# A change to a kernel

A Trainium2 kernel in raw Bass. Each change is traced through the code before it is run; then its result is given, and at the end why.

## The inputs

From the reference program:

~~~python
kernel_name = 'mk_gnn_preln_d1_gnn_r32_9343e1'
~~~

The reference program's inputs, by name, type and shape:

~~~text
x: float32 [3125, 128]
src: int32 [53125]
dst: int32 [53125]
L0_gnn_enc_W: float32 [3, 128, 128]
L0_gnn_enc_b: float32 [3, 128]
L0_gnn_conv_W: float32 [9, 128, 128]
L0_gnn_conv_att_src: float32 [9, 128]
L0_gnn_conv_att_dst: float32 [9, 128]
L0_gnn_conv_b: float32 [9, 128]
L0_gnn_dec_W: float32 [3, 128, 128]
L0_gnn_dec_b: float32 [3, 128]
~~~

## The kernel

This version passes the check below. Parts that the changes do not touch are left out, as marked.

~~~python
import concourse.bass as bass
from concourse import mybir
from collections import namedtuple
from contextlib import ExitStack
F32 = mybir.dt.float32
I32 = mybir.dt.int32
U32 = mybir.dt.uint32
I16 = mybir.dt.int16
BF16 = mybir.dt.bfloat16
ALU = mybir.AluOpType
ACT = mybir.ActivationFunctionType
AX = mybir.AxisListType.X
NODES, FEAT, EDGES, LAYERS = 3125, 128, 53125, 9
SLOPE, LN_EPS, SOFTMAX_EPS = 0.2, 1e-5, 1e-16
LANES = 125
TILES = NODES // LANES
CHUNKS = 5
PER = TILES // CHUNKS
WIDE = PER * LANES
GRAIN = 25
ROWS = EDGES // GRAIN
ROWS_PER_LANE = ROWS // LANES
EDGES_PER_LANE = EDGES // LANES
BLOCK = 20
BLOCKS = -(-NODES // BLOCK)
TURN = 4
LAST_BASE = NODES - BLOCK
LAST_NEW = NODES - BLOCK * (BLOCKS - 1)
HALF = 80
WINDOW = 512
FETCHED = WINDOW - BLOCK
PASSES = WINDOW // 128
CODES = BLOCK * TILES
SHIFT = 12
NOWHERE = (1 << SHIFT) - 1
RING = 4
LEAD = 3
SLOTS = TILES * CHUNKS
TINY = 2.0 ** -64
HUGE = 2.0 ** 64
def gat_program(nc, x, src, dst, enc_W, enc_b, conv_W, att_src, att_dst, conv_b, dec_W, dec_b, out):
    packed_d = nc.dram_tensor("packed_d", [EDGES + FETCHED], I32, kind="Internal").ap()
    firsts_d = nc.dram_tensor("firsts_d", [ROWS], F32, kind="Internal").ap()
    windows_d = nc.dram_tensor("windows_d", [ROWS, FETCHED], I32, kind="Internal").ap()
    counts_d = nc.dram_tensor("counts_d", [LANES, TILES, BLOCKS * BLOCK], F32, kind="Internal").ap()
    overlapping = bass.AP(tensor=packed_d.tensor, offset=0, ap=[[GRAIN, ROWS], [1, FETCHED]])
    top = ExitStack()
    with top:
        def sb(name, shape, dt=F32, stack=top):
            return stack.enter_context(nc.sbuf_tensor(name, shape, dt))
        def sem(name):
            return top.enter_context(nc.semaphore(name))
# ... lines 53 to 56 left out
        psum = top.enter_context(nc.psum_tensor("psum", [128, 8, 512], F32))
# ... lines 58 to 67 left out
def taken(engine, whole, whole_ready, when):
    engine.wait_ge(whole_ready, 1)
    return engine.If(engine.value_load(whole[0:1, 0:1], min_val=0, max_val=1) == when)
def build_counts(nc, src, dst, conv_W, att_src, att_dst, packed_d, firsts_d, windows_d,
                 overlapping, counts, ident, att_cols, whole, whole_ready, psum, sem):
    scope = ExitStack()
    with scope:
        def sb(name, shape, dt=F32, stack=scope):
            return stack.enter_context(nc.sbuf_tensor(name, shape, dt))
# ... lines 77 to 127 left out
        def _(sp):
# ... lines 129 to 140 left out
            sp.wait_ge(firsts_in, 16)
            sp.dma_start(all_firsts[:, :], firsts_d.rearrange("(a j) -> a j", a=1).broadcast_to([HALF, ROWS])).then_inc(firsts_in, 16)
            sp.wait_ge(packed_out, 32)
            sp.dma_start(windows_d[:, :], overlapping).then_inc(windows_out, 16)
        @block.gpsimd
        def _(pool):
            nc.gpsimd.iota(base_i[:, :], [[BLOCK * HALF, 2]], base=0, channel_multiplier=BLOCK).then_inc(pool_setup, 1)
            nc.gpsimd.memset(beyond, NOWHERE << SHIFT).then_inc(pool_setup, 1)
            nc.gpsimd.iota(iota_i[:, :], [[1, CODES]], base=0, channel_multiplier=0,
                           allow_small_or_imprecise_dtypes=True).then_inc(pool_setup, 1)
            nc.gpsimd.iota(lane_numbers[:, :, :], [[1, LANES], [0, PASSES]], base=0, channel_multiplier=0,
                           allow_small_or_imprecise_dtypes=True).then_inc(pool_setup, 1)
            nc.gpsimd.memset(ident[:, :], 0.0).then_inc(pool_setup, 1)
            pool.wait_ge(pool_setup, 5)
# ... lines 155 to 169 left out
        def _(dve):
            done = [0]
            def link(ins):
                done[0] += 1
                ins.then_inc(step, 1)
                dve.wait_ge(step, done[0])
            dve.wait_ge(edges_in, 32)
            nc.vector.tensor_copy(firsts[:, :], edges[:, 1, :].rearrange("p (r g) -> p r g", g=GRAIN)[:, :, 0]).then_inc(firsts_ready, 1)
# ... lines 178 to 188 left out
            nc.vector.tensor_scalar(first_row[:, :], rows_below[:, :], -1.0, 0.0, ALU.add, ALU.max).then_inc(first_row_ready, 1)
            dve.wait_ge(step, done[0])
            nc.vector.memset(product[:, :], 0.0).then_inc(att_step, 1)
            dve.wait_ge(att_step, 1)
# ... lines 193 to 230 left out
            def one_hots(b, odd):
                if not isinstance(b, int) or b > 1:
                    dve.wait_ge(hot_used, PASSES * b - PASSES)
                at = slice(b, b + 1) if isinstance(b, int) else bass.ds(b, 1)
                nc.vector.tensor_tensor(lane_hot[:, odd, :, :], lane_numbers[:, :, :], lane_t[:, at, :].broadcast_to([128, LANES, PASSES]),
                                        ALU.is_equal).then_inc(hot_ready, 1)
                for j in range(PASSES):
                    nc.vector.tensor_scalar(code_hot[:, odd, j, :], iota_i[:, :], code_t[:, j, at], None, ALU.is_equal).then_inc(hot_ready, 1)
            for b in range(TURN):
                one_hots(b, b % 2)
# ... lines 241 to 246 left out
        def _(pe):
            pe.wait_ge(pool_setup, 6)
            for n, part in enumerate((lane_f, code_f)):
                pe.wait_ge(split_ready, n + 1)
                for j in range(PASSES):
                    for k in range(2):
                        at = WINDOW * k + 128 * j
                        last = nc.tensor.transpose(psum[:, 2 * n + j // 2, 256 * (j % 2) + HALF * k:256 * (j % 2) + HALF * (k + 1)],
                                                   part[:, at:at + 128], ident[0:HALF, 0:HALF])
                last.then_inc(turned, 1)
            pe.wait_ge(held_ready, 1)
            nc.tensor.matmul(psum[0:1, 6, 0:2], ones[:, :], held[:, :], start=True, stop=True).then_inc(held_summed, 1)
            def count(b, odd):
                for j in range(PASSES):
                    pe.wait_ge(hot_ready, (PASSES + 1) * b + j + 2)
                    last = nc.tensor.matmul(psum[0:LANES, 4 + odd, 0:CODES], lane_hot[:, odd, :, j], code_hot[:, odd, j, :],
                                            start=j == 0, stop=j == PASSES - 1)
                    last.then_inc(hot_used, 1)
            count(0, 0)
            count(1, 1)
# ... lines 267 to 273 left out
        def _(act):
            for n, part in enumerate((lane_t, code_t)):
                act.wait_ge(turned, n + 1)
                columns_first = part[:, :, :].rearrange("p c j -> p j c") if part is lane_t else part[:, :, :]
                nc.scalar.activation(columns_first.rearrange("p (a b) c -> p a b c", a=2),
                                     psum[:, 2 * n:2 * n + 2, :].rearrange("p a (b c) -> p a b c", b=2)[:, :, :, 0:2 * HALF],
                                     ACT.Copy).then_inc(turned_copied, 1)
            def store(bank, at, first_dst, dsts, number):
                act.wait_ge(hot_used, number * PASSES)
                nc.scalar.activation(counts[:, :, at].rearrange("p t i -> p i t"),
                                     psum[0:LANES, bank, first_dst * TILES:(first_dst + dsts) * TILES].rearrange("p (i t) -> p i t", t=TILES),
                                     ACT.Copy, scale=2.0, bias=-1.0).then_inc(block_stored, 1)
# ... lines 286 to 289 left out
def build_counts_of_any(nc, src, dst, counts_d, whole, whole_ready, psum, sem):
    scope = ExitStack()
    with scope:
        def sb(name, shape, dt=F32):
            return scope.enter_context(nc.sbuf_tensor("any_" + name, shape, dt))
        COLUMNS = EDGES_PER_LANE + TILES
# ... lines 296 to 316 left out
        def _(sp):
            with taken(sp, whole, whole_ready, 0):
                sp.dma_start(dst_i[:, 0:EDGES_PER_LANE], dst.rearrange("(p j) -> p j", p=LANES)).then_inc(edges_in, 16)
                sp.dma_start(src_i[:, 0:EDGES_PER_LANE], src.rearrange("(p j) -> p j", p=LANES)).then_inc(edges_in, 16)
                with sp.Fori(0, BLOCKS) as b:
                    sp.wait_ge(block_copied, b + 1)
                    sp.dma_start(counts_d[:, :, bass.ds(BLOCK * b, BLOCK)], block_counts[:, :, :]).then_inc(block_stored, 16)
                sp.wait_ge(block_stored, 16 * BLOCKS)
        @block.gpsimd
        def _(pool):
            with taken(pool, whole, whole_ready, 0):
                for ends in (src_i, dst_i):
                    nc.gpsimd.iota(ends[:, EDGES_PER_LANE:COLUMNS], [[LANES, TILES]], base=0, channel_multiplier=1).then_inc(loops_set, 1)
                nc.gpsimd.iota(iota_i[:, :], [[1, CODES]], base=0, channel_multiplier=0,
                               allow_small_or_imprecise_dtypes=True).then_inc(loops_set, 1)
        @block.vector
        def _(dve):
            with taken(dve, whole, whole_ready, 0):
                done = [0]
                def link(ins):
                    done[0] += 1
                    ins.then_inc(step, 1)
                    dve.wait_ge(step, done[0])
                dve.wait_ge(edges_in, 32)
                dve.wait_ge(loops_set, 3)
# ... lines 342 to 350 left out
                def one_hots(j):
                    at = slice(j, j + 1) if isinstance(j, int) else bass.ds(j, 1)
                    nc.vector.tensor_scalar(lane_hot[:, :], iota_i[:, 0:LANES], lane_f[:, at], None, ALU.is_equal).then_inc(hot_ready, 1)
                    nc.vector.tensor_scalar(code_hot[:, :], iota_i[:, :], code_f[:, at], None, ALU.is_equal).then_inc(hot_ready, 1)
                def one_block(b):
                    if not isinstance(b, int):
                        dve.wait_ge(hot_used, COLUMNS * b)
                        nc.vector.tensor_scalar(code_f[:, :], code_f[:, :], float(CODES), None, ALU.subtract).then_inc(step, 1)
                        dve.wait_ge(step, b + done[0])
                    one_hots(0)
                    with dve.Fori(1, COLUMNS) as j:
                        dve.wait_ge(hot_used, COLUMNS * b + j)
                        one_hots(j)
                one_block(0)
# ... lines 365 to 367 left out
        def _(pe):
            def add_column(b, j):
                pe.wait_ge(hot_ready, 2 * (COLUMNS * b + j) + 2)
                fixed = isinstance(j, int)
                nc.tensor.matmul(psum[0:LANES, 4, 0:CODES], lane_hot[:, :], code_hot[:, :], start=fixed and j == 0,
                                 stop=fixed and j > 0, skip_group_check=True).then_inc(hot_used, 1)
            def one_block(b):
                if not isinstance(b, int):
                    pe.wait_ge(block_copied, b)
                add_column(b, 0)
                with pe.Fori(1, COLUMNS - 1) as j:
                    add_column(b, j)
                add_column(b, COLUMNS - 1)
# ... lines 381 to 385 left out
        def _(act):
            def one_block(b):
                act.wait_ge(hot_used, COLUMNS * b + COLUMNS)
                if not isinstance(b, int):
                    act.wait_ge(block_stored, 16 * b)
                nc.scalar.activation(block_counts[:, :, :].rearrange("p t i -> p i t"),
                                     psum[0:LANES, 4, 0:CODES].rearrange("p (i t) -> p i t", t=TILES),
                                     ACT.Copy, scale=2.0, bias=-1.0).then_inc(block_copied, 1)
            with taken(act, whole, whole_ready, 0):
                one_block(0)
                with act.Fori(1, BLOCKS) as b:
                    one_block(b)
def network(nc, x, enc_W, enc_b, conv_W, conv_b, dec_W, dec_b, out, counts, counts_d, ident, att_cols,
            whole, whole_ready, psum, sem):
    scope = ExitStack()
    with scope:
        streamed = counts is None
        when = 0 if streamed else 1
        def sb(name, shape, dt=F32):
            return scope.enter_context(nc.sbuf_tensor("any_" + name if streamed else name, shape, dt))
# ... lines 406 to 415 left out
        feat_major = sb("feat_major", [128, WIDE])
# ... lines 417 to 432 left out
        dec_w = spare[:, 0:3 * FEAT].rearrange("p (k n) -> p k n", k=3)
        x_chunk = spare[0:LANES, 384:384 + PER * FEAT]
        result = spare[0:LANES, 1024:1024 + PER * FEAT]
        dec_row = spare[0:1, 1664:1664 + FEAT]
        one_row = spare[0:1, 1800:1800 + LANES]
        if streamed:
            max_tile = sb("max_tile", [LANES, WIDE])
# ... lines 440 to 444 left out
        weights_in = sem("layer_weights_in")
        dec_in = sem("dec_in")
        x_again = sem("x_again")
        stored = sem("stored")
        ones_set = sem("ones_set")
        ln_step = sem("ln_step")
        variance_ready = sem("variance_ready")
        root_ready = sem("root_ready")
        nodes_ready = sem("nodes_ready")
        nodes_turned = sem("nodes_turned")
        feats_ready = sem("feats_ready")
        dense_ready = sem("dense_ready")
        dense_copied = sem("dense_copied")
        hidden_mm = sem("hidden_mm")
        hidden_ready = sem("hidden_ready")
        al_ready = sem("al_ready")
        al_scaled = sem("al_scaled")
        maxed = [sem("maxed_even"), sem("maxed_odd")]
        largest_turned = sem("largest_turned")
        col_step = sem("col_step")
        col_done = sem("col_done")
        cols_ready = sem("cols_ready")
        rows_spread = sem("rows_spread")
        rows_ready = sem("rows_ready")
        distance_ready = sem("distance_ready")
        exponent_ready = sem("exponent_ready")
        clamped = sem("clamped")
        exp_ready = sem("exp_ready")
        weight_ready = sem("weight_ready")
        tile_used = sem("tile_used")
        denom_step = sem("denom_step")
        denom_ready = sem("denom_ready")
        sigmoid_ready = sem("sigmoid_ready")
        result_ready = sem("result_ready")
        block = scope.enter_context(nc.Block())
        SUMS, FINISH, START = 0, 4, 5
        PER_BANK = 512 // LANES
        def piece(bank, i, n=LANES):
            return psum[0:n, bank + i // PER_BANK, LANES * (i % PER_BANK):LANES * (i % PER_BANK) + LANES]
        def sums(even_odd, i, a=0, b=FEAT + 1):
            at = (FEAT + 1) * (i % 3)
            return psum[0:LANES, SUMS + 2 * even_odd + i // 3, at + a:at + b]
        def fresh(second, i, a, b):
            n = 3 - i
            return psum[0:LANES, FINISH + 2 * second + i, 0:n * (FEAT + 2)].rearrange("p (t f) -> p t f", f=FEAT + 2)[:, :, a:b]
        HELD_BACK = PER
        EARLY = TILES - HELD_BACK
        def maxima(ahead, c, first=0, end=TILES):
            return [(ahead, c, t) for t in range(first, end)]
        def in_slots(last_layer):
            own = maxima(0, 1, EARLY) + maxima(0, 2) + maxima(0, 3) + maxima(0, 4)
            done = TILES * (CHUNKS - 1) - 10
            slots = [[] for _ in range(SLOTS)]
            for k, m in enumerate(own):
                slots[k * done // len(own)].append(m)
            if not last_layer:
                for k, m in enumerate(maxima(1, 0, 0, EARLY)):
                    slots[done + k * (SLOTS - 1 - done) // EARLY].append(m)
            return slots
        AT_END = [maxima(1, 1, 0, 2), maxima(1, 1, 2, 11), maxima(1, 0, EARLY), maxima(1, 1, 11, 14), maxima(1, 1, 14, EARLY)]
        BEFORE_LAYERS = [m for c in range(CHUNKS) for to in (0, 1) for m in maxima(0, to, PER * c, PER * c + PER) if (to, c) != (1, CHUNKS - 1)]
        DENOMINATORS, ADD_X = 0, 15
        NEXT_PE, NEXT_ACT = (6, 9), (1, 2, 3, 4, 5, 7, 8, 10, 11, 13)
        DECODER_PE, DECODER_ACT = (4, 7, 10, 13), (1, 1, 2, 2, 3, 5, 5, 8, 8, 11, 11, 14, 14)
        TURN_MAX, COLUMNS, SPREAD, ROWS = 15, 16, 18, TILES - 1 - LEAD
        ENCODER = sorted(((c, stage) for c in range(CHUNKS) for stage in range(5)), key=lambda cs: (2 * cs[0] + cs[1], cs[0]))
        def dense_number(c, stage):
            return [cs for cs in ENCODER if 1 <= cs[1] <= 3].index((c, stage))
        def maxed_at(l, m):
            ahead, c, t = m
            k = following(l) if ahead else l
            return maxed[parity(k, c)], TILES * alike_before(k, c) + t + 1
        node_rows = lambda c: slice(c * WIDE, (c + 1) * WIDE)
        @block.sync
        def _(sp):
            with taken(sp, whole, whole_ready, when):
                for c in range(CHUNKS):
                    sp.dma_start(x_all[:, PER * c:PER * (c + 1), :],
                                 x[node_rows(c), :].rearrange("(t p) f -> p t f", p=LANES)).then_inc(x_in[c], 16)
                sp.dma_start(enc_w, enc_W.rearrange("k i n -> i k n")).then_inc(consts_in, 16)
                sp.dma_start(enc_bias[:, :], enc_b.rearrange("k f -> f k"), allow_slow_non_contiguous=True).then_inc(consts_in, 16)
                sp.dma_start(dec_bias[:, :], dec_b.rearrange("k f -> f k"), allow_slow_non_contiguous=True).then_inc(consts_in, 16)
                sp.dma_start(conv_bias[:, :], conv_b.rearrange("k f -> f k"), allow_slow_non_contiguous=True).then_inc(consts_in, 16)
                def load_tile(tile, loaded, used, count, c, t):
                    sp.wait_ge(used, count)
                    sp.dma_start(tile[:, :], counts_d[:, t, chunk_columns(c)]).then_inc(loaded, 16)
                def load_maxima(l, these, before):
                    for m in these:
                        used, count = maxed_at(l, before) if before else (ones_set, 1)
                        load_tile(max_tile, max_tile_in, used, count, m[1], m[2])
                        before = m
                    return before
                def stream_layer(l):
                    last_layer = isinstance(l.number, int)
                    before = (0, 1, EARLY - 1)
                    for slot, these in enumerate(in_slots(last_layer)):
                        before = load_maxima(l, these, before)
                        load_tile(weigh_tile, weigh_tile_in, tile_used, TILES + SLOTS * l.number + slot, *divmod(slot, TILES))
                        if last_layer and slot % TILES == TILES - 1:
                            c = slot // TILES
                            if c:
                                store_result(c - 1)
                            load_x(c)
                    if not last_layer:
                        load_maxima(l, sum(AT_END, []), before)
                def load_weights(k):
                    at = slice(k, k + 1) if isinstance(k, int) else bass.ds(k, 1)
                    sp.dma_start(weights[:, 0:FEAT], conv_W[at, :, :].rearrange("l k n -> (l k) n")).then_inc(weights_in, 16)
                    sp.dma_start(weights[:, FEAT:FEAT + 2], att_cols[:, at, :].rearrange("p l a -> p (l a)")).then_inc(weights_in, 16)
                def load_x(c):
                    sp.dma_start(x_chunk.rearrange("p (t f) -> p t f", f=FEAT),
                                 x[node_rows(c), :].rearrange("(t p) f -> p t f", p=LANES)).then_inc(x_again, 16)
                def store_result(c):
                    sp.wait_ge(result_ready, c + 1)
                    sp.dma_start(out[node_rows(c), :].rearrange("(t p) f -> p t f", p=LANES),
                                 result.rearrange("p (t f) -> p t f", f=FEAT)).then_inc(stored, 16)
                load_weights(0)
                if streamed:
                    load_maxima(FIRST, BEFORE_LAYERS, None)
                with sp.Fori(0, LAYERS // 2) as pair:
                    for second in range(2):
                        l = Layer(2 * pair + second, second, pair)
                        sp.wait_ge(hidden_mm, CHUNKS * l.number + CHUNKS)
                        load_weights(l.number + 1)
                        if streamed:
                            stream_layer(l)
                sp.wait_ge(tile_used, SLOTS * (LAYERS - 1) + TILES)
                sp.wait_ge(hidden_ready, CHUNKS * LAYERS)
                sp.dma_start(dec_w, dec_W.rearrange("k i n -> i k n")).then_inc(dec_in, 16)
                sp.dma_start(dec_row, dec_b[2:3, :]).then_inc(dec_in, 16)
                if streamed:
                    stream_layer(LAST)
# ... lines 577 to 584 left out
        def _(pool):
            with taken(pool, whole, whole_ready, when):
                nc.gpsimd.memset(hidden[:, 0, :, FEAT:FEAT + 1], 1.0).then_inc(ones_set, 1)
                nc.gpsimd.memset(hidden[:, 1, :, FEAT:FEAT + 1], 1.0).then_inc(ones_set, 1)
                pool.wait_ge(tile_used, SLOTS * (LAYERS - 1) + TILES)
                nc.gpsimd.memset(one_row, 1.0).then_inc(ones_set, 1)
        @block.vector
        def _(dve):
            with taken(dve, whole, whole_ready, when):
                ln = [0]
                def link(ins):
                    ln[0] += 1
                    ins.then_inc(ln_step, 1)
                    dve.wait_ge(ln_step, ln[0])
# ... lines 599 to 613 left out
                def normalise(c):
                    if c > 1:
                        dve.wait_ge(nodes_turned, c - 1)
                    for i in range(PER):
                        t = PER * c + i
                        last = nc.vector.tensor_scalar(nodes[c % 2][:, i, :], x_all[:, t, :], moments[:, t, 0:1],
                                                       spread[:, 1, t:t + 1], ALU.subtract, ALU.mult)
                    last.then_inc(nodes_ready, 1)
                maxima_taken = [0]
                def take_max(l, m, layers_before=None):
# ... lines 624 to 628 left out
                    if t % PER == 0:
                        dve.wait_ge(al_scaled, CHUNKS * k.number + t // PER + 1)
                    if streamed:
                        number = maxima_taken[0] if first_of_all else len(BEFORE_LAYERS) + SLOTS * l.number + maxima_taken[0]
                        dve.wait_ge(max_tile_in, 16 * number + 16)
                    maxima_taken[0] += 1
                    code = max_tile[:, :] if streamed else counts[:, t, chunk_columns(c)]
# ... lines 636 to 639 left out
                    else:
                        dve.wait_ge(done, count - 1)
                        ins = nc.vector.scalar_tensor_tensor(out=own, in0=code, scalar=al_s, in1=own, op0=ALU.min, op1=ALU.max)
                    ins.then_inc(done, 1)
                def columns(l, c):
                    g = step_number(l, c)
# ... lines 646 to 664 left out
                def exponent(l, c, t):
                    g = step_number(l, c)
                    if t == 0:
                        dve.wait_ge(rows_ready, g + 1)
                    dve.wait_ge(distance_ready, TILES * g + t + 1)
                    slot = ring[0:LANES, (TILES * c + t) % RING, :]
                    nc.vector.scalar_tensor_tensor(out=slot, in0=bent_row[:, parity(l, c), :], scalar=al_fifth[:, l.second, t:t + 1],
                                                   in1=slot, op0=ALU.subtract, op1=ALU.min).then_inc(exponent_ready, 1)
                def weigh(l, c, t):
                    g = step_number(l, c)
                    dve.wait_ge(exp_ready, TILES * g + t + 1)
                    slot = ring[0:LANES, (TILES * c + t) % RING, :]
                    if streamed:
                        dve.wait_ge(weigh_tile_in, 16 * (TILES * g + t) + 16)
                    code = weigh_tile[:, :] if streamed else counts[:, t, chunk_columns(c)]
                    nc.vector.scalar_tensor_tensor(out=slot, in0=code, scalar=1.0, in1=slot,
                                                   op0=ALU.add, op1=ALU.mult).then_inc(weight_ready, 1)
                def denominators(l, c):
                    g = step_number(l, c)
                    dve.wait_ge(tile_used, TILES * g + 2 * TILES)
                    dve.wait_ge(nodes_ready, g + CHUNKS)
                    for b, n in ((0, 3), (1, 2)):
                        last = nc.vector.tensor_scalar(
                            denom[:, 3 * b:3 * b + n],
                            psum[0:LANES, SUMS + 2 * parity(l, c) + b, 0:n * (FEAT + 1)].rearrange("p (i f) -> p i f", f=FEAT + 1)[:, :, FEAT],
                            2 * SOFTMAX_EPS, None, ALU.add)
                    last.then_inc(denom_step, 1)
                    dve.wait_ge(denom_step, g + 1)
                    nc.vector.reciprocal(denom[:, :], denom[:, :]).then_inc(denom_ready, 1)
                def add_x(c):
                    dve.wait_ge(sigmoid_ready, c + 1)
                    dve.wait_ge(x_again, 16 * c + 16)
                    nc.vector.tensor_tensor(result, result, x_chunk, ALU.add).then_inc(result_ready, 1)
                def layer(l):
                    last_layer = isinstance(l.number, int)
                    maxima_taken[0] = 0
                    exponent(l, 0, 0)
                    exponent(l, 0, 1)
                    for slot, these in enumerate(in_slots(last_layer)):
                        c, t = divmod(slot, TILES)
                        for m in these:
                            take_max(l, m, True)
                        weigh(l, c, t)
                        if slot + 2 < SLOTS:
                            exponent(l, *divmod(slot + 2, TILES))
                        if c and t == DENOMINATORS:
                            denominators(l, c - 1)
                        if c < CHUNKS - 1 and t == COLUMNS:
                            columns(l, c + 1)
                        if last_layer and c and t == ADD_X:
                            add_x(c - 1)
                    if last_layer:
                        denominators(l, CHUNKS - 1)
                        add_x(CHUNKS - 1)
                        return
                    for n, these in enumerate(AT_END):
                        for m in these:
                            take_max(l, m, True)
                        if n == 0:
                            denominators(l, CHUNKS - 1)
                        if n == 3:
                            columns(following(l), 0)
                normalise(0)
                normalise(1)
                for c in range(CHUNKS):
                    if c + 2 < CHUNKS:
                        normalise(c + 2)
                    for m in BEFORE_LAYERS:
                        if m[2] // PER == c:
                            take_max(FIRST, m)
                columns(FIRST, 0)
                with dve.Fori(0, LAYERS // 2) as pair:
                    for second in range(2):
                        layer(Layer(2 * pair + second, second, pair))
                layer(LAST)
        @block.tensor
        def _(pe):
            with taken(pe, whole, whole_ready, when):
                def turn_nodes(f, rows_read=None, second=0):
                    pe.wait_ge(nodes_ready, f + 1)
                    if rows_read is not None:
                        pe.wait_ge(rows_ready, rows_read)
                    for i in range(PER):
                        last = nc.tensor.transpose(piece(FINISH + 2 * second, i, 128), nodes[second][:, i, :], ident[0:LANES, 0:LANES])
                    last.then_inc(nodes_turned, 1)
                def dense(w, copied, second=0):
                    copied()
                    bank, x_t = FINISH + 2 * second, feats[second]
                    nc.tensor.matmul(psum[:, bank, 0:4 * LANES], w, x_t[:, 0:4 * LANES], start=True, stop=True)
                    nc.tensor.matmul(psum[:, bank + 1, 0:LANES], w, x_t[:, 4 * LANES:WIDE], start=True, stop=True).then_inc(dense_ready, 1)
                def make_hidden(f, k, first, frees_ring=False, second=0):
                    if first:
                        pe.wait_ge(weights_in, 32 * k + 32)
                    for i in range(PER):
                        at = (FEAT + 2) * (i % 3)
                        last = nc.tensor.matmul(psum[0:LANES, FINISH + 2 * second + i // 3, at:at + FEAT + 2],
                                                feats[second][:, LANES * i:LANES * (i + 1)],
                                                weights[:, :], start=True, stop=True)
                        if i == 0 and frees_ring:
                            last.then_inc(tile_used, TILES // CHUNKS)
                    last.then_inc(hidden_mm, 1)
                pe.wait_ge(consts_in, 64)
                for c, stage in ENCODER:
                    if stage == 0:
                        if c > 1:
                            pe.wait_ge(hidden_ready, c - 1)
                        turn_nodes(c, second=c % 2)
                    elif stage == 1:
                        dense(enc_w[:, 0, :], lambda: pe.wait_ge(feats_ready, c + 1), c % 2)
                    elif stage < 4:
                        dense(enc_w[:, stage - 1, :], lambda: pe.wait_ge(dense_copied, dense_number(c, stage - 1) + 1), c % 2)
                    else:
                        pe.wait_ge(dense_copied, dense_number(c, 3) + 1)
                        make_hidden(c, 0, c == 0, frees_ring=True, second=c % 2)
                def turn_largest(l, c):
                    g = step_number(l, c)
                    pe.wait_ge(*maxed_at(l, (0, c, TILES - 1)))
                    if not (isinstance(g, int) and g == 0):
                        pe.wait_ge(rows_ready, g)
                    if isinstance(l.number, int) and l.number == LAYERS - 1:
                        if c > 1:
                            pe.wait_ge(sigmoid_ready, c - 1)
                        pe.wait_ge(hidden_ready, CHUNKS * LAYERS)
                    else:
                        pe.wait_ge(hidden_ready, CHUNKS * (l.number + 1) + max(c - 1, 0))
                    for i in range(PER):
                        last = nc.tensor.transpose(piece(START, i), largest[:, parity(l, c), LANES * i:LANES * (i + 1)], ident[0:LANES, 0:LANES])
                    last.then_inc(largest_turned, 1)
                def spread_rows(l, c):
                    g = step_number(l, c)
                    pe.wait_ge(cols_ready, g + 1)
                    for q in range(2 * PER):
                        last = nc.tensor.transpose(piece(START, q), row_cols[:, q // PER, q % PER:q % PER + 1].broadcast_to([LANES, LANES]),
                                                   ident[0:LANES, 0:LANES])
                        if q % PER_BANK == PER_BANK - 1 or q == 2 * PER - 1:
                            last.then_inc(rows_spread, 1)
                def add_tile(l, c, t):
                    g = step_number(l, c)
                    pe.wait_ge(weight_ready, TILES * g + t + 1)
                    if t == 0:
                        pe.wait_ge(nodes_ready, g + CHUNKS - 1)
                    for i in range(PER):
                        last = nc.tensor.matmul(sums(parity(l, c), i), ring[0:LANES, (TILES * c + t) % RING, LANES * i:LANES * (i + 1)],
                                                hidden[0:LANES, l.second, t, :], start=t == 0 and i % 3 == 0, stop=t == TILES - 1,
                                                skip_group_check=True)
                    last.then_inc(tile_used, 1)
                def rows_used(l, c):
                    return step_number(l, min(c + 1, CHUNKS - 1)) + 1
                def finish_next(l, c):
                    f = step_number(following(l), c)
                    yield lambda: turn_nodes(f, rows_used(l, c))
                    def hid():
                        pe.wait_ge(feats_ready, f + 1)
                        make_hidden(f, l.number + 1, c == 0)
                    yield hid
                def finish_decoder(c):
                    f = LAYERS * CHUNKS + c
                    yield lambda: turn_nodes(f, rows_used(LAST, c))
                    def first():
                        pe.wait_ge(dec_in, 32)
                        dense(dec_w[:, 0, :], lambda: pe.wait_ge(feats_ready, f + 1))
                    yield first
                    yield lambda: dense(dec_w[:, 1, :], lambda: pe.wait_ge(dense_copied, 3 * CHUNKS + 2 * c + 1))
                    def logits():
                        pe.wait_ge(dense_copied, 3 * CHUNKS + 2 * c + 2)
                        pe.wait_ge(ones_set, 3)
                        for i in range(PER):
                            at = psum[0:LANES, FINISH + i // 4, FEAT * (i % 4):FEAT * (i % 4 + 1)]
                            nc.tensor.matmul(at, feat_major[:, LANES * i:LANES * (i + 1)], dec_w[:, 2, :], start=i % 4 == 0, stop=False,
                                             skip_group_check=True)
                            last = nc.tensor.matmul(at, one_row, dec_row, start=False, stop=True, skip_group_check=True)
                        last.then_inc(hidden_mm, 1)
                    yield logits
                def layer(l):
                    last_layer = isinstance(l.number, int)
                    finish = lambda c: list(finish_decoder(c) if last_layer else finish_next(l, c))
                    for slot in range(SLOTS):
                        c, t = divmod(slot, TILES)
                        if t == 0:
                            parts = finish(c - 1) if c else []
                        if parts and t in (DECODER_PE if last_layer else NEXT_PE):
                            parts.pop(0)()
                        if c < CHUNKS - 1 and t == TURN_MAX:
                            turn_largest(l, c + 1)
                        if c < CHUNKS - 1 and t == SPREAD:
                            spread_rows(l, c + 1)
                        add_tile(l, c, t)
                    for part in finish(CHUNKS - 1):
                        part()
                    if not last_layer:
                        turn_largest(following(l), 0)
                        spread_rows(following(l), 0)
                pe.wait_ge(ones_set, 2)
                turn_largest(FIRST, 0)
                spread_rows(FIRST, 0)
                with pe.Fori(0, LAYERS // 2) as pair:
                    for second in range(2):
                        layer(Layer(2 * pair + second, second, pair))
                layer(LAST)
        @block.scalar
        def _(act):
            with taken(act, whole, whole_ready, when):
                def copy_features(func, bias, copied, second):
                    bank = FINISH + 2 * second
                    nc.scalar.activation(feats[second][:, 0:4 * LANES], psum[:, bank, 0:4 * LANES], func, bias=bias)
                    yield
                    nc.scalar.activation(feats[second][:, 4 * LANES:WIDE], psum[:, bank + 1, 0:LANES], func, bias=bias).then_inc(copied, 1)
                    yield
                def copy_feats(f, bias, second=0):
                    act.wait_ge(nodes_turned, f + 1)
                    yield from copy_features(ACT.Relu, bias, feats_ready, second)
                def copy_dense(number, func, bias, second=0):
                    act.wait_ge(dense_ready, number + 1)
                    yield from copy_features(func, bias, dense_copied, second)
                def copy_hidden(k, c, second=0):
                    f = step_number(k, c)
                    al_k, tiny_k, minus_k, fifth_k = (a[:, k.second] for a in (al, al_tiny, al_minus, al_fifth))
                    hidden_k = hidden[0:LANES, k.second]
                    act.wait_ge(hidden_mm, f + 1)
                    for i, n in ((0, 3), (1, 2)):
                        tiles = slice(PER * c + 3 * i, PER * c + 3 * i + n)
                        nc.scalar.activation(al_k[:, tiles, :], fresh(second, i, FEAT, FEAT + 2), ACT.Copy).then_inc(al_ready, 1)
                    own = slice(PER * c, PER * (c + 1))
                    act.wait_ge(al_ready, 2 * f + 2)
                    nc.scalar.mul(tiny_k[:, own], al_k[:, own, 0], TINY)
                    nc.scalar.mul(minus_k[:, own], al_k[:, own, 0], -1.0)
                    nc.scalar.mul(fifth_k[:, own], al_k[:, own, 0], SLOPE).then_inc(al_scaled, 1)
                    yield
                    nc.scalar.activation(hidden_k[:, PER * c:PER * c + 3, 0:FEAT], fresh(second, 0, 0, FEAT), ACT.Copy)
                    yield
                    nc.scalar.activation(hidden_k[:, PER * c + 3:PER * (c + 1), 0:FEAT], fresh(second, 1, 0, FEAT), ACT.Copy).then_inc(hidden_ready, 1)
                    yield
                def run(parts):
                    for _ in parts:
                        pass
                act.wait_ge(consts_in, 64)
                act.wait_ge(variance_ready, 1)
                nc.scalar.activation(spread[:, 1, :], spread[:, 0, :], ACT.Sqrt).then_inc(root_ready, 1)
                for c, stage in ENCODER:
                    if stage == 0:
                        run(copy_feats(c, 0.0, c % 2))
                    elif stage < 4:
                        run(copy_dense(dense_number(c, stage), ACT.Relu if stage < 3 else ACT.Identity,
                                       enc_bias[:, stage - 1:stage], c % 2))
                    else:
                        run(copy_hidden(FIRST, c, c % 2))
                def copy_rows(l, c):
                    g = step_number(l, c)
                    if not (isinstance(g, int) and g == 0):
                        act.wait_ge(distance_ready, TILES * g)
                    bent = bent_row[:, parity(l, c), :]
# ... lines 916 to 921 left out
                    last = nc.scalar.activation(bent[:, 3 * LANES:WIDE], psum[0:LANES, START + 2, 0:2 * LANES], ACT.Copy)
                    last.then_inc(rows_ready, 1)
                def distance(l, c, t):
                    slot = TILES * c + t
                    act.wait_ge(tile_used, TILES + SLOTS * l.number + max(slot - RING + 1, 0))
                    if t == 0:
                        act.wait_ge(rows_ready, step_number(l, c) + 1)
                    nc.scalar.activation(ring[0:LANES, (TILES * c + t) % RING, :], top_row[:, :], ACT.Identity,
                                         bias=al_minus[:, l.second, t:t + 1]).then_inc(distance_ready, 1)
                def clamp(l, c, t):
                    g = step_number(l, c)
                    act.wait_ge(exponent_ready, TILES * g + t + 1)
                    slot = ring[0:LANES, (TILES * c + t) % RING, :]
                    nc.scalar.activation(slot, slot, ACT.Relu).then_inc(clamped, 1)
                def exp(l, c, t):
                    g = step_number(l, c)
                    act.wait_ge(clamped, TILES * g + t + 1)
                    slot = ring[0:LANES, (TILES * c + t) % RING, :]
                    nc.scalar.activation(slot, slot, ACT.Exp, scale=-1.0).then_inc(exp_ready, 1)
                def divide(l, c):
                    g = step_number(l, c)
                    act.wait_ge(denom_ready, g + 1)
                    act.wait_ge(nodes_turned, g + CHUNKS)
                    for i in range(PER):
                        last = nc.scalar.activation(node_major[:, i, :], sums(parity(l, c), i, 0, FEAT), ACT.Copy, scale=denom[:, i:i + 1])
                        if i < PER - 1:
                            yield
                    last.then_inc(nodes_ready, 1)
                    yield
                def finish_next(l, c):
                    yield from divide(l, c)
                    yield from copy_feats(step_number(following(l), c), conv_bias[:, bass.ds(l.number, 1)])
                    yield from copy_hidden(following(l), c)
                def finish_decoder(c):
                    yield from divide(LAST, c)
                    yield from copy_feats(LAYERS * CHUNKS + c, conv_bias[:, LAYERS - 1:LAYERS])
                    for k in range(2):
                        yield from copy_dense(3 * CHUNKS + 2 * c + k, ACT.Relu, dec_bias[:, k:k + 1])
                    act.wait_ge(hidden_mm, LAYERS * CHUNKS + c + 1)
                    act.wait_ge(dec_in, 32)
                    if c:
                        act.wait_ge(stored, 16 * c)
                    nc.scalar.activation(result[:, 0:4 * FEAT], psum[0:LANES, FINISH, 0:4 * FEAT], ACT.Sigmoid)
                    yield
                    nc.scalar.activation(result[:, 4 * FEAT:5 * FEAT], psum[0:LANES, FINISH + 1, 0:FEAT], ACT.Sigmoid).then_inc(sigmoid_ready, 1)
                    yield
                def layer(l):
                    last_layer = isinstance(l.number, int)
                    finish = lambda c: finish_decoder(c) if last_layer else finish_next(l, c)
                    for slot in range(LEAD):
                        distance(l, *divmod(slot, TILES))
                    clamp(l, 0, 0)
                    for slot in range(SLOTS):
                        c, t = divmod(slot, TILES)
                        exp(l, c, t)
                        if slot + 1 < SLOTS:
                            clamp(l, *divmod(slot + 1, TILES))
                        if slot + LEAD < SLOTS:
                            distance(l, *divmod(slot + LEAD, TILES))
                        if c and t == 0:
                            parts = finish(c - 1)
                        if c:
                            for _ in range((DECODER_ACT if last_layer else NEXT_ACT).count(t)):
                                next(parts)
                        if c < CHUNKS - 1 and t == ROWS:
                            copy_rows(l, c + 1)
                    run(finish(CHUNKS - 1))
                    if not last_layer:
                        copy_rows(following(l), 0)
# ... lines 991 to 996 left out
FIRST, LAST = Layer(0, 0, 0), Layer(LAYERS - 1, 0, LAYERS // 2)
def following(l):
    return Layer(l.number + 1, 1 - l.second, l.pair + l.second)
def step_number(l, c):
    return CHUNKS * l.number + c
def parity(l, c):
    return (CHUNKS * l.second + c) % 2
def alike_before(l, c):
    return CHUNKS * l.pair + (CHUNKS * l.second + c) // 2
def tile_range(c):
    return slice(PER * c, PER * (c + 1))
def chunk_columns(c):
    return slice(WIDE * c, WIDE * (c + 1))
_INS = ["x", "src", "dst", "L0_gnn_enc_W", "L0_gnn_enc_b", "L0_gnn_conv_W", "L0_gnn_conv_att_src",
        "L0_gnn_conv_att_dst", "L0_gnn_conv_b", "L0_gnn_dec_W", "L0_gnn_dec_b"]
def kernel(**inputs):
# ... lines 1013 to 1018 left out
    for name in _INS:
        a = _np.ascontiguousarray(inputs[name])
        arrays[f"in_{name}"] = a
        args.append(nc.dram_tensor(f"in_{name}", a.shape, _mybir.dt.from_np(a.dtype), kind="ExternalInput").ap())
    args.append(nc.dram_tensor("out_0", (NODES, FEAT), F32, kind="ExternalOutput").ap())
# ... lines 1024 to 1028 left out
~~~

## The check

Each version is built for the chip and then run in the instruction-level simulator with its race detector on. The run must end, and the outputs must be finite and agree with the reference within bounds. A version can fail by a data race, a semaphore race, a deadlock, NaN or inf, wrong values, a read of memory that it has not written, or a refusal by the build. The simulator fills memory that was never written with NaN and refuses most reads of bytes that still belong to an earlier tile.

## Change 1, to the kernel above

~~~diff
--- before.py
+++ after.py
@@ -493,20 +493,20 @@
             return [(ahead, c, t) for t in range(first, end)]
         def in_slots(last_layer):
             own = maxima(0, 1, EARLY) + maxima(0, 2) + maxima(0, 3) + maxima(0, 4)
-            done = TILES * (CHUNKS - 1) - 10
+            done = TILES * (CHUNKS - 1) - 9
             slots = [[] for _ in range(SLOTS)]
             for k, m in enumerate(own):
                 slots[k * done // len(own)].append(m)
             if not last_layer:
                 for k, m in enumerate(maxima(1, 0, 0, EARLY)):
-                    slots[done + k * (SLOTS - 1 - done) // EARLY].append(m)
+                    slots[done + 2 + k * (SLOTS - 3 - done) // EARLY].append(m)
             return slots
         AT_END = [maxima(1, 1, 0, 2), maxima(1, 1, 2, 11), maxima(1, 0, EARLY), maxima(1, 1, 11, 14), maxima(1, 1, 14, EARLY)]
-        BEFORE_LAYERS = [m for c in range(CHUNKS) for to in (0, 1) for m in maxima(0, to, PER * c, PER * c + PER) if (to, c) != (1, CHUNKS - 1)]
+        BEFORE_LAYERS = [(0, to, t) for t in range(TILES) for to in (0, 1) if to == 0 or t < EARLY]
         DENOMINATORS, ADD_X = 0, 15
-        NEXT_PE, NEXT_ACT = (6, 9), (1, 2, 3, 4, 5, 7, 8, 10, 11, 13)
+        NEXT_PE, NEXT_ACT = (6, 9, 10, 11, 12, 13), (1, 2, 3, 4, 5, 7, 8, 14, 15, 16)
         DECODER_PE, DECODER_ACT = (4, 7, 10, 13), (1, 1, 2, 2, 3, 5, 5, 8, 8, 11, 11, 14, 14)
-        TURN_MAX, COLUMNS, SPREAD, ROWS = 15, 16, 18, TILES - 1 - LEAD
+        TURN_MAX, COLUMNS, SPREAD, ROWS = 15, 16, (17, 18, 19), TILES - 1 - LEAD
         ENCODER = sorted(((c, stage) for c in range(CHUNKS) for stage in range(5)), key=lambda cs: (2 * cs[0] + cs[1], cs[0]))
         def dense_number(c, stage):
             return [cs for cs in ENCODER if 1 <= cs[1] <= 3].index((c, stage))
@@ -762,7 +762,13 @@
                                                 weights[:, :], start=True, stop=True)
                         if i == 0 and frees_ring:
                             last.then_inc(tile_used, TILES // CHUNKS)
+                        if i < PER - 1:
+                            yield
                     last.then_inc(hidden_mm, 1)
+                    yield
+                def run(parts):
+                    for _ in parts:
+                        pass
                 pe.wait_ge(consts_in, 64)
                 for c, stage in ENCODER:
                     if stage == 0:
@@ -775,7 +781,7 @@
                         dense(enc_w[:, stage - 1, :], lambda: pe.wait_ge(dense_copied, dense_number(c, stage - 1) + 1), c % 2)
                     else:
                         pe.wait_ge(dense_copied, dense_number(c, 3) + 1)
-                        make_hidden(c, 0, c == 0, frees_ring=True, second=c % 2)
+                        run(make_hidden(c, 0, c == 0, frees_ring=True, second=c % 2))
                 def turn_largest(l, c):
                     g = step_number(l, c)
                     pe.wait_ge(*maxed_at(l, (0, c, TILES - 1)))
@@ -798,6 +804,7 @@
                                                    ident[0:LANES, 0:LANES])
                         if q % PER_BANK == PER_BANK - 1 or q == 2 * PER - 1:
                             last.then_inc(rows_spread, 1)
+                            yield
                 def add_tile(l, c, t):
                     g = step_number(l, c)
                     pe.wait_ge(weight_ready, TILES * g + t + 1)
@@ -812,51 +819,50 @@
                     return step_number(l, min(c + 1, CHUNKS - 1)) + 1
                 def finish_next(l, c):
                     f = step_number(following(l), c)
-                    yield lambda: turn_nodes(f, rows_used(l, c))
-                    def hid():
-                        pe.wait_ge(feats_ready, f + 1)
-                        make_hidden(f, l.number + 1, c == 0)
-                    yield hid
+                    turn_nodes(f, rows_used(l, c))
+                    yield
+                    pe.wait_ge(feats_ready, f + 1)
+                    yield from make_hidden(f, l.number + 1, c == 0)
                 def finish_decoder(c):
                     f = LAYERS * CHUNKS + c
-                    yield lambda: turn_nodes(f, rows_used(LAST, c))
-                    def first():
-                        pe.wait_ge(dec_in, 32)
-                        dense(dec_w[:, 0, :], lambda: pe.wait_ge(feats_ready, f + 1))
-                    yield first
-                    yield lambda: dense(dec_w[:, 1, :], lambda: pe.wait_ge(dense_copied, 3 * CHUNKS + 2 * c + 1))
-                    def logits():
-                        pe.wait_ge(dense_copied, 3 * CHUNKS + 2 * c + 2)
-                        pe.wait_ge(ones_set, 3)
-                        for i in range(PER):
-                            at = psum[0:LANES, FINISH + i // 4, FEAT * (i % 4):FEAT * (i % 4 + 1)]
-                            nc.tensor.matmul(at, feat_major[:, LANES * i:LANES * (i + 1)], dec_w[:, 2, :], start=i % 4 == 0, stop=False,
-                                             skip_group_check=True)
-                            last = nc.tensor.matmul(at, one_row, dec_row, start=False, stop=True, skip_group_check=True)
-                        last.then_inc(hidden_mm, 1)
-                    yield logits
+                    turn_nodes(f, rows_used(LAST, c))
+                    yield
+                    pe.wait_ge(dec_in, 32)
+                    dense(dec_w[:, 0, :], lambda: pe.wait_ge(feats_ready, f + 1))
+                    yield
+                    dense(dec_w[:, 1, :], lambda: pe.wait_ge(dense_copied, 3 * CHUNKS + 2 * c + 1))
+                    yield
+                    pe.wait_ge(dense_copied, 3 * CHUNKS + 2 * c + 2)
+                    pe.wait_ge(ones_set, 3)
+                    for i in range(PER):
+                        at = psum[0:LANES, FINISH + i // 4, FEAT * (i % 4):FEAT * (i % 4 + 1)]
+                        nc.tensor.matmul(at, feat_major[:, LANES * i:LANES * (i + 1)], dec_w[:, 2, :], start=i % 4 == 0, stop=False,
+                                         skip_group_check=True)
+                        last = nc.tensor.matmul(at, one_row, dec_row, start=False, stop=True, skip_group_check=True)
+                    last.then_inc(hidden_mm, 1)
+                    yield
                 def layer(l):
                     last_layer = isinstance(l.number, int)
-                    finish = lambda c: list(finish_decoder(c) if last_layer else finish_next(l, c))
+                    finish = lambda c: finish_decoder(c) if last_layer else finish_next(l, c)
                     for slot in range(SLOTS):
                         c, t = divmod(slot, TILES)
-                        if t == 0:
-                            parts = finish(c - 1) if c else []
-                        if parts and t in (DECODER_PE if last_layer else NEXT_PE):
-                            parts.pop(0)()
+                        if c and t == 0:
+                            parts = finish(c - 1)
+                        if c and t in (DECODER_PE if last_layer else NEXT_PE):
+                            next(parts)
                         if c < CHUNKS - 1 and t == TURN_MAX:
                             turn_largest(l, c + 1)
-                        if c < CHUNKS - 1 and t == SPREAD:
-                            spread_rows(l, c + 1)
+                            spreading = spread_rows(l, c + 1)
+                        if c < CHUNKS - 1 and t in SPREAD:
+                            next(spreading)
                         add_tile(l, c, t)
-                    for part in finish(CHUNKS - 1):
-                        part()
+                    run(finish(CHUNKS - 1))
                     if not last_layer:
                         turn_largest(following(l), 0)
-                        spread_rows(following(l), 0)
+                        run(spread_rows(following(l), 0))
                 pe.wait_ge(ones_set, 2)
                 turn_largest(FIRST, 0)
-                spread_rows(FIRST, 0)
+                run(spread_rows(FIRST, 0))
                 with pe.Fori(0, LAYERS // 2) as pair:
                     for second in range(2):
                         layer(Layer(2 * pair + second, second, pair))
~~~

### Trace

**Step 1. The diff, hunk by hunk.**
- `in_slots`: `done` goes from 90 to 91. The ahead maxima are placed at `done + 2 + k * (SLOTS - 3 - done) // EARLY`. This touches `largest`, `maxed`, and the waits on `al_scaled`.
- `BEFORE_LAYERS`: the same kind of tuples, now ordered by `t`.
- `NEXT_PE` has six entries. The last three entries of `NEXT_ACT` become 14, 15, 16. `SPREAD` becomes (17, 18, 19).
- `make_hidden` becomes a generator, and a `run` helper is added on the tensor side. In the layers it touches banks 4 and 5 and `hidden_mm`.
- The encoder call is wrapped in `run`.
- `spread_rows` yields after each bank; banks 5 to 7, `rows_spread`.
- `finish_next`, `finish_decoder` and `layer` are driven by `next`, with the same waits and increments.

**Step 2. Maxima within a layer.** PER = 5, TILES = 25, SLOTS = 125, EARLY = 20. `own` has 5 + 75 = 80 entries at `k * 91 // 80`.
- First: k = 0 is slot 0. Middle: k = 54, the last of chunk 3, is slot 61. Last: k = 79 is slot 89.
- `turn_largest` for chunks 2, 3 and 4 stands at tensor slots 40, 65 and 90, so each chunk's last maximum precedes its turn in the vector order.
- The ahead maxima run from slot 93 to 93 + 19·31//20 = 122, inside the 125 lists. Their bank of `largest` was last turned for chunk 3 at slot 65.

The opening lines of `take_max` are left out, so its own wait for reuse is not seen. The printed placement gives no trouble.

**Step 3. Does an ahead maximum wait too early on `al_scaled`?** The entry t = 15 falls at slot 93 + 15·31//20 = 116 and needs next-layer chunk 3. Its `fifth_k` write belongs to the eighth part, now at scalar slot 114. At that slot the scalar engine asks for `exponent_ready` of tile 115, issued by the vector engine in slot 113, and for tiles through 113. None of these needs vector slot 116, so this placement by itself adds no cycle.

**Step 4. `BEFORE_LAYERS`.** The new list has 25 + 20 = 45 entries, as before. The vector loop filters by `m[2] // PER == c`, and the list is ascending in `t`, so the vector order equals the sync queue's load order. The tail is still chunk 0, t = 20 to 24.

**Step 5. Generator part counts.**
- `make_hidden` yields four times in the loop and once after, so five. With `turn_nodes` that is six, equal to the length of `NEXT_PE`.
- `spread_rows` has ten transposes with yields at q = 3, 7, 9: three, matching `SPREAD`.
- `finish_decoder` yields four times, for four `DECODER_PE` entries.
- `run(...)` wraps the encoder call, the final chunk and both complete spreads, so no body is left unexecuted.

`next` therefore never runs off the end.

**Step 6. When is the last hidden matmul, against its reader?** The last part runs at t = 13 and increments `hidden_mm`. The scalar part that waits `act.wait_ge(hidden_mm, f + 1)` is the eighth. `divide` yields five times, `copy_feats` twice, `copy_hidden` three times: ten in all. In `NEXT_ACT` the eighth is t = 14, the ninth t = 15, the tenth t = 16. The tensor engine's t = 9 part waits on `feats_ready`, set by the seventh scalar part at t = 8. The scalar slot 8 needs tiles through 7 only. This handshake holds.

**Step 7. Does bank 5 stay ordered?** FINISH is 4 and START is 5, so the hidden matmuls for i = 3, 4 and `turn_largest` share bank 5. The guard is in `turn_largest`: `pe.wait_ge(hidden_ready, CHUNKS * (l.number + 1) + max(c - 1, 0))`. The PSUM page of the Trainium skill counts a write against a read by another engine in one bank and quadrant as a collision, so this wait is needed. It closes the collision question, but it raises another: can it be met at t = 15, when `hidden_ready` is now incremented by the tenth part at t = 16?

**Step 8. First trip where it matters: l = 0, chunk 0.** `turn_largest(l, 1)` at slot 15 asks for 5·1 + 0 = 5. The encoder's five `copy_hidden` calls give 5, so it passes. No `parts` exist in chunk 0.

**Step 9. Chunk 1, slot 40 (t = 15).** The tensor engine calls `turn_largest(l, 2)` before `add_tile(l, 1, 15)`. It asks for `hidden_ready` ≥ 5 + 1 = 6. The value is 5, and the sixth increment is on the second hidden copy, the tenth part, in scalar slot 41.

Scalar slot 41 executes in this order:
- `exp` of tile 41 and `clamp` of tile 42. The latter needs `exponent` of 42, which the vector engine issues in slot 40 after weighing tile 40. That is reachable.
- `distance(l, *divmod(44, TILES))`, whose line is `act.wait_ge(tile_used, TILES + SLOTS * l.number + max(slot - RING + 1, 0))`. With slot 44 and RING 4 it asks for 25 + 0 + 41 = 66.
- Only then `next(parts)`, the tenth part.

`tile_used` starts at 25 from the encoder (five increments of 5) and rises by one per `add_tile`. With the tensor engine standing before tile 40, tiles 0 to 39 are done: 25 + 40 = 65. The value 66 needs `add_tile` of slot 40, which follows `turn_largest` in tensor program order.

**Step 10. Can anything break the cycle?** The tensor engine waits for the sixth `hidden_ready`; the scalar engine stands at the wait for the 66th `tile_used` ahead of the instruction that would give it. The only other increments of `tile_used` are the encoder's, already counted, and `hidden_ready` has no other printed increment. Both waits are in-order commands of their own engine's block, so nothing later can pass them. The counts are independent of timing. In the printed starting version the tenth part was at t = 13, where `distance` of slot 41 asked for tiles through 37, so the wait at slot 40 could be met.

**Step 11. Remaining places.** `SPREAD` at 17 follows `columns` at vector slot 16; the body of `columns` is partly left out. Chunk 0 would meet that order before the cycle, and the printed lines show no obstacle. The sums in banks 0 to 3 are not touched by the interleaved hidden matmuls. The last layer's `DECODER_ACT` is unchanged.

**Step 12. Weighing.** The cycle at slot 40 of the first layer is certain on every schedule and uses only printed lines. No printed line shows an earlier race or wrong value. `streamed` or not, both variants run these same tensor and scalar lines. The forecast is that the run stops with the tensor engine on `hidden_ready` and the scalar engine on `tile_used`.

Verdict before the run: it deadlocks (chance of passing: 3 in 100).

### Result

The version deadlocked.

~~~text
DeadlockException: Deadlock detected!
simulate(): machine quiescent with 20 timeline(s) still parked — deadlock:
  core 0 I-13034: parked on SemWait { wait: SyncWait { sync_type: semaphore, id: 142, ant_name: Some("hidden_ready"), wait_mode: sem_ge_reg, wait_value: None, wait_reg: Some("PE_tmp_13031") }, receive_overhead_ns: 29 }
  core 0 I-19914: parked on SemWait { wait: SyncWait { sync_type: semaphore, id: 158, ant_name: Some("tile_used"), wait_mode: sem_ge_reg, wait_value: None, wait_reg: Some("Activation_tmp_19911") }, receive_overhead_ns: 8 }
  core 0 I-2462: parked on SemWait { wait: SyncWait { sync_type: semaphore, id: 147, ant_name: Some("largest_turned"), wait_mode: sem_ge_reg, wait_value: None, wait_reg: Some("DVE_tmp_2459") }, receive_overhead_ns: 7 }
  core 0 I-70622: parked on SemWait { wait: SyncWait { sync_type: semaphore, id: 141, ant_name: Some("hidden_mm"), wait_mode: sem_ge_reg, wait_value: None, wait_reg: Some("SP_tmp_706") }, receive_overhead_ns: 0 }
[cut]
~~~

## Trying a fix

Step 9 found it: `PE_tmp_13031` parks on `hidden_ready`, `Activation_tmp_19911` on `tile_used`; the cut message prints no counts. `TURN_MAX` must be at least the last entry of `NEXT_ACT`, 16. Moving it keeps the new spreading of parts.

~~~diff
--- before.py
+++ after.py
@@ -507,5 +507,5 @@
         NEXT_PE, NEXT_ACT = (6, 9, 10, 11, 12, 13), (1, 2, 3, 4, 5, 7, 8, 14, 15, 16)
         DECODER_PE, DECODER_ACT = (4, 7, 10, 13), (1, 1, 2, 2, 3, 5, 5, 8, 8, 11, 11, 14, 14)
-        TURN_MAX, COLUMNS, SPREAD, ROWS = 15, 16, (17, 18, 19), TILES - 1 - LEAD
+        TURN_MAX, COLUMNS, SPREAD, ROWS = 16, 16, (17, 18, 19), TILES - 1 - LEAD
         ENCODER = sorted(((c, stage) for c in range(CHUNKS) for stage in range(5)), key=lambda cs: (2 * cs[0] + cs[1], cs[0]))
         def dense_number(c, stage):
~~~

At slot 41 the tensor engine has issued tile 40 before it asks for the sixth `hidden_ready`, so `distance` of slot 44 gets its 66. `columns` in vector slot 41 needs that turn, and its weights and exponents for earlier tiles are already issued; `SPREAD` follows at 17. The turns of chunks 2 to 4 still follow their maxima, which end by slot 89. The left-out waits of `take_max` and `columns` remain the risk. Chance of passing: 88 in 100.

The patched version passed the check.

The run confirms that the simulator's check no longer meets the deadlock once the turn stands at slot 16; the patched version was not run on a chip. The patch cures the fault and keeps every other line of the change. It gives up the one slot between the turn and `columns`, which now share slot 16. By the arithmetic, lowering the last entry of `NEXT_ACT` to 15 would do as well: `distance` of slot 43 asks for 65. That is not run.

## Why change 1 failed

The deciding rule comes from the code: each engine meets its waits in program order, and a count that a wait asks for must be reachable without anything that stands behind that same wait, directly or through another engine.

The starting kernel had the same waits. It was protected by the place of the tenth scalar part, at t = 13, two slots before the turn. A chip would hang too: the debugging page of the Trainium skill lists unsatisfiable semaphore waits as a cause.

The trace in hindsight. Steps 9 and 10 decided it, and they hold. Step 6 checked only the `hidden_mm` and `feats_ready` handshake, and steps 7 to 9 went on to the last part. For the check, the pass settles the doubts left in steps 2 and 11 over the unseen lines of `take_max` and `columns`: the maxima placement, the `BEFORE_LAYERS` order and the generators all remain in the patched version, where the turn moves to slot 16 and still precedes the spread at 17 to 19.

To carry over. When work interleaved by slot number is moved later on one engine, or the wait for it is moved earlier on another, recount every wait ahead of it in that slot, such as a ring's lead wait, against the slot at which the other engine waits for its result.
